# A change to a kernel

A Trainium2 kernel in raw Bass. Each change is traced through the code before it is run; then its result is given, and at the end why.

## The inputs

From the reference program:

~~~python
kernel_name = 'mk_vit_tower_d1_tok_img256_r4_ca8fe8'
~~~

The reference program's inputs, by name, type and shape:

~~~text
x: float32 [16, 1, 224, 224]
L0_tok_W: float32 [64, 64]
L0_tok_b: float32 [64]
L0_attn_Wk: float32 [64, 64]
L0_attn_Wq: float32 [64, 64]
L0_attn_Wv: float32 [64, 64]
L0_attn_Wlr: float32 [64, 1]
L0_attn_blr: float32 [1]
L0_attn_Ws: float32 [2, 64, 64]
L0_attn_bs: float32 [2, 64]
L0_ffn_ln1_w: float32 [64]
L0_ffn_ln2_w: float32 [64]
L0_ffn_wq: float32 [64, 64]
L0_ffn_wk: float32 [32, 64]
L0_ffn_wv: float32 [32, 64]
L0_ffn_wo: float32 [64, 64]
L0_ffn_router_w: float32 [8, 64]
L0_ffn_w1: float32 [8, 170, 64]
L0_ffn_w2: float32 [8, 64, 170]
L0_ffn_w3: float32 [8, 170, 64]
~~~

## The kernel

This version passes the check below. Parts that the changes do not touch are left out, as marked.

~~~python
from contextlib import ExitStack
import numpy as np
import concourse.bass as bass
from concourse import mybir
F32 = mybir.dt.float32
F32R = mybir.dt.float32r
BF16 = mybir.dt.bfloat16
ALU = mybir.AluOpType
ACT = mybir.ActivationFunctionType
AX = mybir.AxisListType
IMAGES = 16
SIDE = 28
TOK = SIDE * SIDE
TP = 112
NT = TOK // TP
D = 64
PATCH = 8
NH, NKV, HD = 4, 2, 16
QK = (NH + NKV) * HD
NE, HID = 8, 170
PAIRS = NE // 2
MAIN = 128
TAIL = HID - MAIN
TAIL_W = 64 + TAIL
PAIR_W = 2 * MAIN + TAIL_W
CHUNKS = [(0, 4), (4, 7)]
BANK = 512
LR, WD, MAX_ALR, EPS_ADAM = 0.001, 0.01, 0.1, 1e-8
EPS_LN, EPS_RMS, EPS_TOP = 1e-5, 1e-6, 1e-9
NEG = -1e30
Q_ROWS = 96
C_ID = 0
C_MASK = C_ID + 128
C_SELH = C_MASK + TP
C_SELL = C_SELH + 3 * 128
C_PAIR = C_SELL + 3 * 128
C_DEN = C_PAIR + PAIRS * 128
C_FOLD = C_DEN + 128
C_LOW64 = C_FOLD + 64
C_LOW32 = C_LOW64 + 1
C_MAXROW = C_LOW32 + 1
C_RANK = C_MAXROW + NH
C_HALF = C_RANK + NT * NE
C_ALL = C_HALF + NT
def shape_constants():
# ... lines 46 to 48 left out
    for out in range(3):
        for r in range(128):
            part, d = (r % 64) // 16, r % 16
            src = (out * 2 + r // 64) * HD + d
            low = part % 2 if out < 2 else part // 2
            c[src, (C_SELL if low else C_SELH) + out * 128 + r] = 1
    for p in range(PAIRS):
        for r in range(128):
# ... lines 57 to 63 left out
    c[32:64, C_LOW32] = -1
    for h in range(NH):
        c[64 + h, C_MAXROW + h] = -1
    c[:, C_RANK:C_RANK + NT * NE] = np.tile(np.arange(NE, 0, -1), NT)
# ... lines 68 to 72 left out
    cos = np.tile(np.cos(emb).T, (NH + NKV, 1))
    sin = np.tile((np.sin(emb) * sign).T, (NH + NKV, 1))
    return c, np.stack([cos, sin], 1).astype(np.float32)
class Image:
    def __init__(self, patch, hx_row, h, x1, xt, at, a1, ke, xc, sq, sg, si, sp1, sp2, dp, dz, dz1, st, bank):
        self.patch, self.hx_row, self.h, self.x1, self.xt, self.at = patch, hx_row, h, x1, xt, at
        self.a1, self.ke, self.xc, self.sq, self.sg, self.si = a1, ke, xc, sq, sg, si
        self.sp1, self.sp2, self.dp, self.dz, self.dz1, self.st = sp1, sp2, dp, dz, dz1, st
        self.bank = bank
class Steps:
    def __init__(self, eng, sem):
        self.eng, self.sem, self.start, self.n, self.base = eng, sem, 0, 0, 0
    def round(self, i, per):
        self.n, self.base = 0, self.start + i * per
    def link(self, ins):
        self.n += 1
        ins.then_inc(self.sem, 1)
        self.eng.wait_ge(self.sem, self.base + self.n)
def vit_block(nc, A):
    ctx = ExitStack()
    with ctx:
        def sb(name, shape, dt=F32):
            return ctx.enter_context(nc.sbuf_tensor(name, shape, dt))
        def sem(name):
            return ctx.enter_context(nc.semaphore(name))
# ... lines 98 to 112 left out
        NA = 2 * QK + NKV * HD
        NB = NE
# ... lines 115 to 125 left out
        hx_store = nc.dram_tensor("hx_store", (TP, IMAGES, 2 * NT * D), F32, kind="Internal").ap()
# ... lines 127 to 148 left out
        xd2 = sb("xd2", [TP, NT, 2, D])
        xd = sb("xd", [TP, NT, 2, D])
        xh = sb("xh", [128, TOK], F32R)
        xs = sb("xs", [128, TOK], F32R)
        xm = sb("xm", [128, TOK], F32R)
        xmh = sb("xmh", [128, TOK], F32R)
        qk = sb("qk", [QK, TOK])
        qkh = sb("qkh", [QK, TOK], F32R)
        qkl = sb("qkl", [QK, TOK], F32R)
        qx = sb("qx", [Q_ROWS, NH, TOK], F32R)
        kx = sb("kx", [Q_ROWS, NKV, TOK], F32R)
        v1 = sb("v1", [TP, NT, NKV, 32])
        mx = sb("mx", [TP, NT, 32])
        pt = sb("pt", [128, 2, NH, TOK])
        mraw = pt[:].rearrange("p a h n -> p (a h n)")[:, 0:2 * PAIRS * PAIR_W]
        rden = sb("rden", [TP, NT, NH])
        ke2 = sb("ke2", [TP, NT, D + 2])
        yn = sb("yn", [128, TOK])
        qk_sin = yn[0:QK, :]
        rt = sb("rt", [TP, 8, NT, NE])
        wt = sb("wt", [TP, NT, 40])
        wth = xmh[0:40, :]
        wts = sb("wts", [40, TOK], F32R)
        bw = sb("bw", [128, 2, 448])
        su = sb("su", [128, 2, 448])
# ... lines 174 to 180 left out
        IM = []
# ... lines 182 to 192 left out
        P = ctx.enter_context(nc.psum_tensor("P", [128, 8, BANK], F32))
        flat = P[:, :, :].rearrange("p b n -> p (b n)")
        def tiles(b):
            return P[0:TP, b, 0:NT * D].rearrange("p (t f) -> p t f", f=D)
        def tok_cols(c):
            t0, t1 = CHUNKS[c]
            return slice(t0 * TP, t1 * TP)
        def width(c):
            return (CHUNKS[c][1] - CHUNKS[c][0]) * TP
        def is_image(i, which):
            return isinstance(i, int) and i == which
        def in_turn(*stages):
            order, stages = stages[0], list(stages[1:])
            for which in order:
                next(stages[which], None)
            for stage in stages:
                for _ in stage:
                    pass
        def second_pass(eng, memory, prepare, maxima, scores, after, route, experts, finish):
            none = lambda: iter(())
            in_scores = [0, 1, 0, 2, 0, 2, 0, 2, 0, 2, 2, 3, 0, 2, 3, 0, 2, 3, 0, 3, 0, 3, 0, 3, 0, 3, 0]
            in_experts = [0, 1, 0, 1, 0, 2, 0, 1, 0, 2, 0, 1, 2, 0, 1, 2, 0, 2, 0, 2, 0, 2, 0, 3, 3, 0, 3, 3, 0, 3, 0, 3, 0, 3, 0, 3, 0, 3, 0, 3, 0, 3, 0, 3, 3, 0, 3, 0, 3, 3, 0, 3, 0, 3, 3, 0, 3, 0, 3, 0, 3, 0, 3, 0, 3, 0, 3, 0, 3, 0, 3, 0, 3]
            def round_(i, first=False, second=False, last=False):
                in_turn(in_scores, scores(i), none() if first or second else finish(i - 2),
                        none() if last else memory(i + 1), none() if first else route(i - 1))
                in_turn(in_experts, none() if first else experts(i - 1), after(i),
                        none() if last else prepare(i + 1), none() if last else maxima(i + 1))
            for stage in (memory, prepare, maxima):
                in_turn([], stage(0))
            round_(0, first=True)
            round_(1, second=True)
            with eng.Fori(2, IMAGES - 1) as i:
                round_(i)
            round_(IMAGES - 1, last=True)
            in_turn([], finish(IMAGES - 2))
            for stage in (route, experts, finish):
                in_turn([], stage(IMAGES - 1))
        names = """loaded set_done weights_split wz0_ps wproj_ready dve_steps
            nws_ready wz_ps wqproj_ready hx_back hx_free pre_ps ar_ready a1_used
            xd_ready xd_ps xh_ready xs_ready qk_ps v_saved rope_done qkh_ready qkl_ready spread_ps qx_zero
            smax_ps smax_read mxt_ps mrow_act mrow_dve st_ps exp_done diag_done pv_ps pv_saved den_ps
            yn_ready rden_ready rdent_ps wo_ps logit_ps logit_read exp_r wt_ready wt_ps wth_ready wts_ready bw_ps
            bw_saved h1_ps h3_ps hh_ready y_ps z_ready z_added fold_ps out_ready out_sent
            pool_set waited tanh_z tanh_z2 rope_read rows0_ready rows1_ready held post_steps pre_steps route_steps z2_used wo_used rest_ready
            rstd_post rstd_pre silu_done var_post var_pre xd2_ps xd2_ready xm_ready xmh_ready""".split()
        S = {n: sem(n) for n in names}
        in_first = """patch_in patch_used h_ps h_saved var_ready rstd_ready x1_ready hx_stored xt_ps xt_ready proj_ps
            keys_saved alr_ready si1_ready slope1_ready a1_ready values_read z2_ps sig2 si2_ready
            dz2_ready da_ps dz1_ready grad_ps dve_steps grads_summed pool_steps""".split()
        S1 = [{n: sem(f"{n}_{s}") for n in in_first} for s in range(2)]
        def first_pass(eng, image):
            with eng.Fori(0, IMAGES // 2) as r:
                in_turn([0, 1] * 10, image(r, 0), image(r, 1))
# ... lines 246 to 270 left out
            def hx_in(i):
                sp.wait_ge(S["hx_free"], i + 1)
                sp.dma_start(hx_row,
                             hx_store[:, bass.ds(i, 1), :].rearrange("p a n -> p (a n)")).then_inc(S["hx_back"], 16)
            def result_out(i):
                sp.wait_ge(S["out_ready"], i + 2)
                sp.dma_start(A["out"][:, bass.ds(i * NT, NT), :], res[:]).then_inc(S["out_sent"], 16)
# ... lines 278 to 285 left out
        N_LOADS = 19
        @block.gpsimd
        def _(pool):
            setting = Steps(pool, S["pool_set"])
            settings = [(v1[:], 0.0), (mx[:], 0.0), (wt[:], 0.0), (gacc[:], 0.0),
                        (kx[64:96, :, :].bitcast(F32), 1.0), (wproj[:, 193:194], 0.0),
                        (v1[:, :, :, HD:HD + 1], 1.0)]
            for m in IM:
# ... lines 294 to 300 left out
            def image(r, s):
                m, S = IM[s], S1[s]
                pool.wait_ge(S["var_ready"], r + 1)
                nc.gpsimd.tensor_tensor(m.st[:, 3, :], m.st[:, 2, :], half, ALU.pow).then_inc(S["rstd_ready"], 1)
                yield
                yield
                pool.wait_ge(S["si1_ready"], r + 1)
                nc.gpsimd.tensor_tensor(m.sp1, m.si, m.sg, ALU.mult).then_inc(S["pool_steps"], 1)
                nc.gpsimd.tensor_tensor(m.sq, m.si, m.sg, ALU.add).then_inc(S["pool_steps"], 1)
                pool.wait_ge(S["pool_steps"], 2 + 2 * r)
                nc.gpsimd.tensor_tensor(m.sp1, m.sq, m.sp1, ALU.subtract).then_inc(S["slope1_ready"], 1)
                yield
            first_pass(pool, image)
            def rstd(stats, asked, given, count):
                pool.wait_ge(S[asked], count)
                nc.gpsimd.tensor_tensor(stats[:, 3, :], stats[:, 2, :], half, ALU.pow).then_inc(S[given], 1)
                pool.wait_ge(S[given], count)
            def memory(i):
                for k in range(4):
                    yield
                rstd(st, "var_pre", "rstd_pre", 2 * i + 1)
                yield
                rstd(st, "var_pre", "rstd_pre", 2 * i + 2)
                yield
            def prepare(i):
                pool.wait_ge(S["xd_ps"], 2 * i + 1)
                pool.sem_inc(S["waited"], 1)
                nc.gpsimd.memset(qx[64:96, :, :].bitcast(F32), 0.0).then_inc(S["qx_zero"], 1)
                pool.wait_ge(S["qx_zero"], i + 1)
                yield
            def maxima(i):
                yield
            def scores(i):
                for n, (kb, q0, q1) in enumerate(PIECES):
                    if q0 == kb * TP:
                        for hp in range(2):
                            pool.wait_ge(S["exp_done"], i * 22 + 2 * n + hp + 1)
                            pool.sem_inc(S["waited"], 1)
                            d = pt[0:TP, kb % 2, 2 * hp:2 * hp + 2, kb * TP:(kb + 1) * TP]
                            nc.gpsimd.affine_select(out=d, in_=d, compare_op=ALU.is_ge, fill=0.0, base=0,
                                                    pattern=[[0, 2], [1, TP]], channel_multiplier=-1
                                                    ).then_inc(S["diag_done"], 1)
                    yield
            def after(i):
                for k in range(3):
                    yield
                rstd(st2, "var_post", "rstd_post", i + 1)
                yield
            def route(i):
                yield
            def finish(i):
                yield
            def experts(j):
                for n in range(27):
                    if n % 3 == 2 and n > 2:
                        g = n // 3 - 1
                        c, p = g // PAIRS, g % PAIRS
                        w, cols = width(c), tok_cols(c)
                        if p == 0:
                            yield
                            continue
                        pool.wait_ge(S["z_ready"], 8 * j + g + 1)
                        before = zz[:, 0, 0:w] if p == 1 else zacc[:, cols]
                        ins = nc.gpsimd.tensor_tensor(zacc[:, cols], before, zz[:, g % 2, 0:w], ALU.add)
                        ins.then_inc(S["z_added"], 2 if p == 1 else 1)
                        pool.wait_ge(S["z_added"], 8 * j + g + 1)
                    yield
            second_pass(pool, memory, prepare, maxima, scores, after, route, experts, finish)
        @block.tensor
        def _(pe):
            mm = nc.tensor.matmul
            def transposes(src, rows, b, ready):
                pe.sem_inc(S["waited"], 1)
                for c, (t0, t1) in enumerate(CHUNKS):
                    for t in range(t0, t1):
                        last = nc.tensor.transpose(P[0:rows, b + c, (t - t0) * TP:(t - t0 + 1) * TP],
                                                   src(t), ident[0:TP, 0:TP])
                    last.then_inc(ready, 1)
            pe.wait_ge(S["loaded"], 16 * N_LOADS)
            pe.wait_ge(S["set_done"], 1)
            mm(P[0:D, 0, 0:D], wk_t[:], ws[0:D, 0, :], start=True, stop=True).then_inc(S["wz0_ps"], 1)
            pe.wait_ge(S["wproj_ready"], 1)
            def tiled(b, lhs, rhs, ready):
                for t in range(NT):
                    last = mm(P[0:TP, b, t * D:(t + 1) * D], lhs(t), rhs, start=True, stop=True)
                last.then_inc(ready, 1)
            def image(r, s):
# ... lines 388 to 427 left out
            pe.wait_ge(S["nws_ready"], 1)
            mm(P[0:D, 0, 0:D], wq_t[:], nws[0:D, 0, :], start=True, stop=True).then_inc(S["wz_ps"], 1)
            pe.wait_ge(S["wqproj_ready"], 1)
            pe.wait_ge(S["weights_split"], 1)
            pe.sem_inc(S["hx_free"], 1)
            def turned(src):
                return lambda t: src[:, t, :, :].rearrange("p a f -> p (a f)")
            def memory(i):
                pe.wait_ge(S["hx_back"], 16 * i + 16)
                transposes(lambda t: x1[:, t, :], D, 4, S["pre_ps"])
                yield
                pe.wait_ge(S["ar_ready"], 4 * i + 2)
                for t in range(NT):
                    last = mm(flat[0:TP, 4 * BANK + t * 128:4 * BANK + t * 128 + 128], xt[:, t * TP:(t + 1) * TP],
                              wqproj[:], start=True, stop=True)
                last.then_inc(S["pre_ps"], 1)
                yield
                pe.wait_ge(S["a1_used"], i + 1)
                transposes(lambda t: a1[:, t, 0:D], D, 4, S["pre_ps"])
                yield
                pe.wait_ge(S["ar_ready"], 4 * i + 4)
                tiled(4, lambda t: at[:, t * TP:(t + 1) * TP], nws[:, 1, :], S["pre_ps"])
                yield
                pe.wait_ge(S["z2_used"], i + 1)
                yield
            def prepare(i):
# ... lines 454 to 461 left out
                for c in range(2):
                    if c == 1:
                        pe.wait_ge(S["rope_read"], 2 * i + 1)
                    for k in range(2):
                        for w in (wah, wal):
                            last = mm(P[0:QK, k, 0:width(c)], w[:, k * QK:(k + 1) * QK],
                                      xs[:, tok_cols(c)], start=(w is wah), stop=(w is wal))
                    last.then_inc(S["qk_ps"], 1)
                    yield
                pe.wait_ge(S["rope_read"], 2 * i + 2)
                for t in range(NT):
                    for w in (wah, wal):
                        last = mm(P[0:TP, 0, t * 32:(t + 1) * 32], xs[:, t * TP:(t + 1) * TP], w[:, 2 * QK:],
                                  start=(w is wah), stop=(w is wal))
                last.then_inc(S["qk_ps"], 1)
# ... lines 477 to 479 left out
                for o in range(3):
                    for c in range(2):
                        if o:
                            pe.wait_ge(S["rows0_ready" if c == 0 else "rows1_ready"], 3 * i + o)
                        mm(P[:, c, 0:width(c)], sel[0:QK, o, :], qkh[:, tok_cols(c)], start=True, stop=False)
                        mm(P[:, c, 0:width(c)], sel[0:QK, 3 + o, :], qkl[:, tok_cols(c)], start=False,
                           stop=True).then_inc(S["spread_ps"], 1)
                    yield
            def maxima(i):
                pe.wait_ge(S["qx_zero"], i + 1)
                pe.wait_ge(S["rows0_ready"], 3 * i + 3)
                pe.wait_ge(S["rows1_ready"], 3 * i + 3)
                for qt in range(NT):
                    for h in range(NH):
                        n = qt * NH + h
                        o = (n % 2) * BANK if qt < 4 else 0
                        if n >= 2:
                            pe.wait_ge(S["smax_read"], 28 * i + n - (1 if qt < 4 else 0))
                        keys = (qt + 1) * TP
                        for k0 in range(0, keys, BANK):
                            k1 = min(keys, k0 + BANK)
                            diag = max(k0, qt * TP)
                            mm(flat[0:TP, o + k0:o + k1], qx[:, h, qt * TP:keys], kx[:, h // 2, k0:k1],
                               start=True, stop=diag >= k1)
                            if diag < k1:
                                last = mm(flat[0:TP, o + diag:o + k1], idb[:],
                                          maskb[:, diag - qt * TP:k1 - qt * TP], start=False, stop=True)
                        last.then_inc(S["smax_ps"], 1)
                        if qt >= 4 or h % 2:
                            yield
            def scores(i):
                pe.wait_ge(S["smax_read"], 28 * i + 28)
                for c, (t0, t1) in enumerate(CHUNKS):
                    for t in range(t0, t1):
                        last = mm(P[64:96, c, (t - t0) * TP:(t - t0 + 1) * TP], mx[:, t, :], ident[0:TP, 0:TP],
                                  start=True, stop=True)
                    last.then_inc(S["mxt_ps"], 1)
                pe.wait_ge(S["mrow_act"], 4 * i + 4)
                pe.wait_ge(S["mrow_dve"], 4 * i + 4)
                def weights(n):
                    kb, q0, q1 = PIECES[n]
                    for hp in range(2):
                        m = 2 * n + hp
                        if m >= 2:
                            pe.wait_ge(S["exp_done"], 22 * i + m - 1)
                        for j in range(2):
                            last = mm(P[0:TP, (m % 2) * 2 + j, 0:q1 - q0], kx[:, hp, kb * TP:(kb + 1) * TP],
                                      qx[:, 2 * hp + j, q0:q1], start=True, stop=True)
                        last.then_inc(S["st_ps"], 1)
                def values(n):
                    kb, q0, q1 = PIECES[n]
                    pe.wait_ge(S["exp_done"], 22 * i + 2 * n + 2)
                    if q0 == kb * TP:
                        pe.wait_ge(S["diag_done"], 14 * i + 2 * kb + 2)
                    c = q0 >= 448
                    for h in range(NH):
                        last = mm(P[32 * h:32 * h + 32, 6 + c, q0 - 448 * c:q1 - 448 * c], v1[:, kb, h // 2, :],
                                  pt[0:TP, kb % 2, h, q0:q1], start=(kb == 0), stop=(kb == (6 if c else 3)))
                    last.then_inc(S["pv_ps"], 1)
                weights(0)
                yield
                if not is_image(i, 0):
                    pe.wait_ge(S["out_ready"], i)
                for n in range(1, len(PIECES) + 1):
                    if n < len(PIECES):
                        weights(n)
                    values(n - 1)
                    yield
            def after(i):
                pe.wait_ge(S["pv_saved"], 2 * i + 2)
                for t in range(NT):
                    last = mm(P[0:TP, 0, t * NH:(t + 1) * NH], pv[:, t * TP:(t + 1) * TP],
                              con[:, C_DEN:C_DEN + NH], start=True, stop=True)
                last.then_inc(S["den_ps"], 1)
                yield
                pe.wait_ge(S["rden_ready"], i + 1)
# ... lines 556 to 562 left out
            def route(i):
                pe.wait_ge(S["xd2_ready"], i + 1)
                transposes(turned(xd2), 128, 4, S["xd2_ps"])
                yield
                pe.wait_ge(S["xm_ready"], 2 * i + 2)
                for t in range(NT):
                    for w in (wrh, wrl):
                        last = mm(P[0:TP, 4, t * NE:(t + 1) * NE], xm[:, t * TP:(t + 1) * TP], w[:],
                                  start=(w is wrh), stop=(w is wrl))
                last.then_inc(S["logit_ps"], 1)
                for k in range(4):
                    yield
                pe.wait_ge(S["wt_ready"], i + 1)
                transposes(lambda t: wt[:, t, :], 40, 4, S["wt_ps"])
                yield
                pe.wait_ge(S["wts_ready"], 2 * i + 2)
                yield
            def experts(j):
                def up(n):
                    c, p, k = n // 12, n // 3 % 4, n % 3
                    m = TAIL_W if k == 2 else MAIN
                    for b, ready, freed in ((2, "h1_ps", "silu_done"), (4, "h3_ps", "hh_ready")):
                        if n >= 2:
                            pe.wait_ge(S[freed], 24 * j + n - 1)
                        o = p * PAIR_W + k * MAIN + (b // 4) * PAIRS * PAIR_W
                        for w in (wmh, wml):
                            last = mm(P[0:m, b + n % 2, 0:width(c)], w[:, o:o + m], xm[:, tok_cols(c)],
                                      start=(w is wmh), stop=(w is wml))
                        last.then_inc(S[ready], 1)
                def down(g):
                    c, p = g // 4, g % 4
                    w = width(c)
                    if g >= 1:
                        pe.wait_ge(S["bw_saved"], 8 * j + g)
                    mm(P[:, 7, 0:w], selp[:, p, :], wts[:, tok_cols(c)], start=True,
                       stop=True).then_inc(S["bw_ps"], 1)
                    pe.wait_ge(S["hh_ready"], 24 * j + 3 * g + 3)
                    if g >= 1:
                        pe.wait_ge(S["z_ready"], 8 * j + g)
                    for e in range(2):
                        mm(P[64 * e:64 * e + 64, 6, 0:w], w2[:, 3 * p + e, :], hh[:, g % 2, e, 0:w], start=True,
                           stop=False)
                    for e in range(2):
                        last = mm(P[64 * e:64 * e + 64, 6, 0:w], w2[64 * e:64 * e + TAIL, 3 * p + 2, :],
                                  hh[64 * e:64 * e + TAIL, g % 2, 2, 0:w], start=False, stop=True)
                    last.then_inc(S["y_ps"], 1)
                for n in range(26):
                    if n < 24:
                        up(n)
                    if n % 3 == 1 and n > 1:
                        down(n // 3 - 1)
                    yield
            def finish(j):
                pe.wait_ge(S["z_added"], 8 * j + 8)
                for t in range(NT):
                    last = mm(P[0:TP, 6, t * D:(t + 1) * D], zacc[:, t * TP:(t + 1) * TP],
                              con[:, C_FOLD:C_FOLD + 64], start=True, stop=True)
                last.then_inc(S["fold_ps"], 1)
                yield
            second_pass(pe, memory, prepare, maxima, scores, after, route, experts, finish)
        @block.scalar
        def _(act):
            copy = lambda out, in_: nc.scalar.activation(out, in_, ACT.Copy)
            def evacuate(dst, rows, b, ps, ready, i, per, n):
                for c in range(2):
                    act.wait_ge(S[ps], i * per + n + c)
                    copy(dst[0:rows, tok_cols(c)], P[0:rows, b + c, 0:width(c)]).then_inc(S[ready], 1)
            act.wait_ge(S["set_done"], 1)
            def image(r, s):
                m, S = IM[s], S1[s]
                b = m.bank
                def evacuate(dst, n):
                    for c in range(2):
                        act.wait_ge(S["xt_ps"], 6 * r + n + c)
                        copy(dst[0:D, tok_cols(c)], P[0:D, b + c, 0:width(c)]).then_inc(S["xt_ready"], 1)
# ... lines 638 to 644 left out
                act.wait_ge(S["proj_ps"], r + 1)
                pr = flat[0:TP, b * BANK:b * BANK + NT * 256].rearrange("p (t f) -> p t f", f=256)
                nc.scalar.activation(m.sg, pr[:, :, 0:D], ACT.Sigmoid)
                copy(m.ke[:, :, 0:D], pr[:, :, D:2 * D]).then_inc(S["keys_saved"], 1)
# ... lines 649 to 659 left out
            def memory(i):
                evacuate(xt, D, 4, "pre_ps", "ar_ready", i, 6, 1)
                yield
                act.wait_ge(S["pre_ps"], 6 * i + 3)
                zq = flat[0:TP, 4 * BANK:4 * BANK + NT * 128].rearrange("p (t f) -> p t f", f=128)
                nc.scalar.activation(sg[:], zq[:, :, 0:D], ACT.Tanh, scale=0.5).then_inc(S["tanh_z"], 1)
                yield
                evacuate(at, D, 4, "pre_ps", "ar_ready", i, 6, 4)
                yield
                act.wait_ge(S["pre_ps"], 6 * i + 6)
                nc.scalar.activation(sg[:], tiles(4), ACT.Tanh, scale=0.5).then_inc(S["tanh_z2"], 1)
                yield
            def spread_rows(o, c):
                dst, first = kx if o == 2 else qx, 0 if o == 2 else 2 * o
                copy(dst[0:64, first, tok_cols(c)], P[0:64, c, 0:width(c)])
                return copy(dst[0:64, first + 1, tok_cols(c)], P[64:128, c, 0:width(c)])
# ... lines 676 to 689 left out
                    for c, taken in enumerate(("rows0_ready", "rows1_ready")):
                        act.wait_ge(S["spread_ps"], 6 * i + 2 * o + c + 1)
                        spread_rows(o, c).then_inc(S[taken], 1)
                    yield
            def maxima(i):
                yield
            def scores(i):
                act.wait_ge(S["mxt_ps"], 2 * i + 1)
                for h in range(NH):
                    nc.scalar.activation(qx[64:96, h, tok_cols(0)], P[64:96, 0, 0:width(0)], ACT.Copy,
                                         scale=con[64:96, C_MAXROW + h:C_MAXROW + h + 1]
                                         ).then_inc(S["mrow_act"], 1)
                for n, (kb, q0, q1) in enumerate(PIECES):
                    if kb >= 2:
                        act.wait_ge(S["pv_ps"], 11 * i + first_piece(kb - 1))
                    for hp in range(2):
                        m = 2 * n + hp
                        act.wait_ge(S["st_ps"], 22 * i + m + 1)
                        b = (m % 2) * 2
                        nc.scalar.activation(pt[0:TP, kb % 2, 2 * hp:2 * hp + 2, q0:q1],
                                             P[0:TP, b:b + 2, 0:q1 - q0], ACT.Exp,
                                             scale=float(HD) ** -0.5).then_inc(S["exp_done"], 1)
                    yield
                act.wait_ge(S["pv_ps"], 11 * i + 11)
                for c in range(2):
                    copy(pv[:, tok_cols(c)], P[:, 6 + c, 0:width(c)]).then_inc(S["pv_saved"], 1)
            def after(i):
                yield
            def route(i):
                evacuate(xmh, 128, 4, "xd2_ps", "xmh_ready", i, 2, 1)
                yield
                act.wait_ge(S["logit_read"], i + 1)
                nc.scalar.activation(rt[:, 1, :, :], rt[:, 0, :, :], ACT.Exp).then_inc(S["exp_r"], 1)
                for k in range(4):
                    yield
                evacuate(wth, 40, 4, "wt_ps", "wth_ready", i, 2, 1)
                yield
            def finish(i):
                yield
            def experts(j):
                for n in range(26):
                    if n < 24:
                        w = width(n // 12)
                        r = TAIL_W if n % 3 == 2 else MAIN
                        act.wait_ge(S["h1_ps"], 24 * j + n + 1)
                        if n >= 2:
                            act.wait_ge(S["hh_ready"], 24 * j + n - 1)
                        nc.scalar.activation(su[0:r, n % 2, 0:w], P[0:r, 2 + n % 2, 0:w],
                                             ACT.Silu).then_inc(S["silu_done"], 1)
                    if n % 3 == 1 and n > 1:
                        g = n // 3 - 1
                        w = width(g // 4)
                        act.wait_ge(S["bw_ps"], 8 * j + g + 1)
                        if g >= 2:
                            act.wait_ge(S["z_ready"], 8 * j + g - 1)
                        copy(bw[:, g % 2, 0:w], P[:, 7, 0:w]).then_inc(S["bw_saved"], 1)
                    yield
            second_pass(act, memory, prepare, maxima, scores, after, route, experts, finish)
        @block.vector
        def _(dve):
            V = nc.vector
            chain = Steps(dve, S["dve_steps"])
            link = chain.link
            def over_tiles(s, n=D):
                return s.unsqueeze(2).broadcast_to([TP, NT, n])
            def variance(src, centre, var, link, st, sq, xc=None):
                if centre:
                    link(V.reduce_sum(st[:, 0, :], src, axis=AX.X))
                    link(V.scalar_tensor_tensor(xc, over_tiles(st[:, 0, :]), -1.0 / D, src, ALU.mult, ALU.add))
                    src = xc
                link(V.tensor_tensor(sq, src, src, ALU.mult))
                link(V.reduce_sum(st[:, 5, :], sq, axis=AX.X))
                V.tensor_scalar(st[:, 2, :], st[:, 5, :], 1.0 / D, EPS_LN if centre else EPS_RMS, ALU.mult,
                                ALU.add).then_inc(var, 1)
# ... lines 764 to 841 left out
            def twice(dup, src, stats, ready):
                V.tensor_tensor(dup[:], src.unsqueeze(2).broadcast_to([TP, NT, 2, D]),
                                stats[:, 3, :].unsqueeze(2).unsqueeze(3).broadcast_to([TP, NT, 2, D]),
                                ALU.mult).then_inc(ready, 1)
            def low_parts(dst, high, low, b, given, ready, i):
                r = dst.shape[0]
                for c in range(2):
                    dve.wait_ge(S[given], 2 * i + c + 1)
                    V.scalar_tensor_tensor(dst[:, tok_cols(c)], high[:, tok_cols(c)].bitcast(F32),
                                           con[0:r, low:low + 1], P[0:r, b + c, 0:width(c)], ALU.mult,
                                           ALU.add).then_inc(S[ready], 1)
# ... lines 853 to 855 left out
            def memory(i):
                pre.round(i, D_MEMORY)
                yield
                zq = flat[0:TP, 4 * BANK:4 * BANK + NT * 128].rearrange("p (t f) -> p t f", f=128)
                dve.wait_ge(S["tanh_z"], i + 1)
                pre.link(V.scalar_tensor_tensor(sq[:], sg[:], 1.0, zq[:, :, 0:D], ALU.add, ALU.mult))
                V.scalar_tensor_tensor(a1[:, :, 0:D], sq[:], 0.5, zq[:, :, D:], ALU.mult,
                                       ALU.add).then_inc(S["a1_used"], 1)
                dve.wait_ge(S["a1_used"], i + 1)
                pre.link(V.tensor_tensor(h2[:], a1[:, :, 0:D], h_in, ALU.add))
                dve.sem_inc(S["hx_free"], 1)
                yield
                yield
                dve.wait_ge(S["tanh_z2"], i + 1)
                V.scalar_tensor_tensor(sq[:], sg[:], 1.0, tiles(4), ALU.add, ALU.mult).then_inc(S["z2_used"], 1)
                dve.wait_ge(S["z2_used"], i + 1)
                pre.link(V.scalar_tensor_tensor(h2[:], sq[:], 0.5, h2[:], ALU.mult, ALU.add))
                yield
                variance(h2[:], True, S["var_pre"], pre.link, st, sq[:], xc[:])
                yield
                dve.wait_ge(S["rstd_pre"], 2 * i + 1)
                pre.link(V.tensor_tensor(x2[:], xc[:], over_tiles(st[:, 3, :]), ALU.mult))
                variance(x2[:], False, S["var_pre"], pre.link, st, sq[:])
                yield
                dve.wait_ge(S["rstd_pre"], 2 * i + 2)
                twice(xd, x2[:], st, S["xd_ready"])
                assert pre.n == D_MEMORY, pre.n
                yield
# ... lines 884 to 888 left out
                    V.tensor_tensor(qk[:, tok_cols(c)], P[0:QK, 0, 0:width(c)], rope[:, 0, tok_cols(c)], ALU.mult)
                    V.tensor_tensor(qk_sin[:, tok_cols(c)], P[0:QK, 1, 0:width(c)], rope[:, 1, tok_cols(c)],
                                    ALU.mult).then_inc(S["rope_read"], 1)
                    yield
                dve.wait_ge(S["rope_read"], 2 * i + 2)
                V.tensor_tensor(qk[:], qk[:], qk_sin[:], ALU.add).then_inc(S["rope_done"], 1)
                dve.wait_ge(S["qkh_ready"], i + 1)
                V.tensor_tensor(qkl[:], qk[:], qkh[:].bitcast(F32), ALU.subtract).then_inc(S["qkl_ready"], 1)
                yield
                for o in range(3):
                    yield
            def maxima(i):
                for qt in range(NT):
                    for h in range(NH):
                        n = qt * NH + h
                        dve.wait_ge(S["smax_ps"], 28 * i + n + 1)
                        o = (n % 2) * BANK if qt < 4 else 0
                        V.reduce_max(mx[:, qt, h:h + 1], flat[0:TP, o:o + (qt + 1) * TP],
                                     axis=AX.X).then_inc(S["smax_read"], 1)
                        if qt >= 4 or h % 2:
                            yield
            def scores(i):
                dve.wait_ge(S["mxt_ps"], 2 * i + 2)
                for h in range(NH):
                    V.tensor_scalar(qx[64:96, h, tok_cols(1)], P[64:96, 1, 0:width(1)],
                                    con[64:96, C_MAXROW + h:C_MAXROW + h + 1], None,
                                    ALU.mult).then_inc(S["mrow_dve"], 1)
                yield
                if not is_image(i, 0):
                    sum_up(i - 1)
                V.tensor_copy(h2_held[:], h2[:])
                V.tensor_copy(x2_held[:], x2[:]).then_inc(S["held"], 1)
                dve.wait_ge(S["held"], i + 1)
                yield
            rank = con[0:TP, C_RANK:C_RANK + NT * NE].rearrange("p (t e) -> p t e", e=NE)
            def after(i):
                post.round(i, D_AFTER)
                link = post.link
                dve.wait_ge(S["den_ps"], i + 1)
                link(V.reciprocal(rden[:], P[0:TP, 0, 0:NT * NH].rearrange("p (t h) -> p t h", h=NH)))
                V.tensor_copy(xd2[:].rearrange("p t a (b n) -> p t (a b) n", n=32),
                              rden[:].unsqueeze(3).broadcast_to([TP, NT, NH, 32])).then_inc(S["rden_ready"], 1)
                yield
                for c in range(2):
# ... lines 933 to 946 left out
            def sum_up(i):
                V.tensor_tensor(rest[:], h2_held[:], x2_held[:], ALU.add).then_inc(S["rest_ready"], 1)
                dve.wait_ge(S["rest_ready"], i + 1)
            def route(i):
                low_parts(xm, xmh, C_LOW64, 4, "xmh_ready", "xm_ready", i)
                yield
                router.round(i, D_ROUTER)
                link = router.link
                dve.wait_ge(S["logit_ps"], i + 1)
                lg = P[0:TP, 4, 0:NT * NE].rearrange("p (t e) -> p t e", e=NE)
                link(V.reduce_max(st2[:, 0, :], lg, axis=AX.X))
                V.tensor_tensor(rs(0), lg, over_tiles(st2[:, 0, :], NE), ALU.subtract).then_inc(S["logit_read"], 1)
                yield
                dve.wait_ge(S["exp_r"], i + 1)
                link(V.reduce_sum(st2[:, 1, :], rs(1), axis=AX.X))
                link(V.reciprocal(st2[:, 1, :], st2[:, 1, :]))
                link(V.tensor_tensor(rs(1), rs(1), over_tiles(st2[:, 1, :], NE), ALU.mult))
                src = rs(1)
                for k in range(2):
                    link(V.reduce_max(st2[:, 4 + k, :], src, axis=AX.X))
                    link(V.tensor_tensor(rs(3), src, over_tiles(st2[:, 4 + k, :], NE), ALU.is_equal))
                    link(V.tensor_tensor(rs(3), rs(3), rank, ALU.mult))
                    link(V.reduce_max(st2[:, 6, :], rs(3), axis=AX.X))
                    link(V.tensor_tensor(rs(4 + k), rank, over_tiles(st2[:, 6, :], NE), ALU.is_equal))
                    if k == 0:
                        link(V.scalar_tensor_tensor(rs(2), rs(4), -2.0, rs(1), ALU.mult, ALU.add))
                        src = rs(2)
                    yield
                link(V.tensor_tensor(rs(5), rs(5), rs(4), ALU.add))
                link(V.tensor_tensor(rs(1), rs(1), rs(5), ALU.mult))
                link(V.reduce_sum(st2[:, 6, :], rs(1), axis=AX.X))
                link(V.tensor_scalar(st2[:, 6, :], st2[:, 6, :], EPS_TOP, None, ALU.add))
                link(V.reciprocal(st2[:, 6, :], st2[:, 6, :]))
                link(V.tensor_tensor(wt[:, :, 0:NE], rs(1), over_tiles(st2[:, 6, :], NE), ALU.mult))
                V.tensor_copy(wt[:, :, 32:40], wt[:, :, 0:NE]).then_inc(S["wt_ready"], 1)
                yield
                low_parts(wts, wth, C_LOW32, 4, "wth_ready", "wts_ready", i)
                assert router.n == D_ROUTER, router.n
                yield
            def experts(j):
                if is_image(j, IMAGES - 1):
                    sum_up(j)
                for n in range(27):
                    m = n - 1
                    if 0 <= m < 24:
                        w = width(m // 12)
                        r = TAIL_W if m % 3 == 2 else MAIN
                        g = m // 3
                        dve.wait_ge(S["silu_done"], 24 * j + m + 1)
                        dve.wait_ge(S["h3_ps"], 24 * j + m + 1)
                        if g >= 2:
                            dve.wait_ge(S["y_ps"], 8 * j + g - 1)
                        V.tensor_tensor(hh[0:r, g % 2, m % 3, 0:w], su[0:r, m % 2, 0:w],
                                        P[0:r, 4 + m % 2, 0:w], ALU.mult).then_inc(S["hh_ready"], 1)
                    if n % 3 == 2 and n > 2:
                        g = n // 3 - 1
                        w = width(g // 4)
                        dve.wait_ge(S["y_ps"], 8 * j + g + 1)
                        dve.wait_ge(S["bw_saved"], 8 * j + g + 1)
                        if g >= 2:
                            dve.wait_ge(S["z_added"], 8 * j + g - 1)
                        V.tensor_tensor(zz[:, g % 2, 0:w], bw[:, g % 2, 0:w], P[:, 6, 0:w],
                                        ALU.mult).then_inc(S["z_ready"], 1)
                    yield
            def finish(j):
                dve.wait_ge(S["fold_ps"], j + 1)
                dve.wait_ge(S["out_sent"], j * 16 + 16)
                V.tensor_tensor(res[:], rest[:], tiles(6), ALU.add).then_inc(S["out_ready"], 1)
                dve.wait_ge(S["out_ready"], j + 2)
                yield
            second_pass(dve, memory, prepare, maxima, scores, after, route, experts, finish)
PIECES = [(kb, q0, q1) for kb in range(NT)
          for q0, q1 in (((kb * TP, 448), (448, TOK)) if kb < 4 else ((kb * TP, TOK),))]
def first_piece(kb):
    return next(n for n, p in enumerate(PIECES) if p[0] == kb)
# ... lines 1022 to 1061 left out
def kernel(**inputs):
    import concourse.bacc as bacc
    from concourse.bass_utils import run_bass_kernel_spmd
    arrays = lay_out(**{k: np.asarray(v) for k, v in inputs.items()})
    nc = bacc.Bacc("TRN2", target_bir_lowering=False, num_devices=1)
    aps = {k: nc.dram_tensor(f"in_{k}", v.shape, F32, kind="ExternalInput").ap() for k, v in arrays.items()}
    out = nc.dram_tensor("out_tokens", (IMAGES * TOK, D), F32, kind="ExternalOutput").ap()
    aps["out"] = out.rearrange("(t p) f -> p t f", p=TP)
    vit_block(nc, aps)
    r = run_bass_kernel_spmd(nc, [{f"in_{k}": v for k, v in arrays.items()}], core_ids=[0])
    return r.results[0]["out_tokens"].reshape(IMAGES, TOK, D)
~~~

## The check

Each version is built for the chip and then run in the instruction-level simulator with its race detector on. The run must end, and the outputs must be finite and agree with the reference within bounds. A version can fail by a data race, a semaphore race, a deadlock, NaN or inf, wrong values, a read of memory that it has not written, or a refusal by the build. The simulator fills memory that was never written with NaN and refuses most reads of bytes that still belong to an earlier tile. The race detector takes semaphore waits and drains, with what follows from them, as order. Queue order serves between TensorE's matmuls and transposes, except in the row-tile case below; on another engine it does not order a compute instruction's write after an earlier compute instruction's read, whatever the distance. It also counts as data races, when nothing orders them, two engines on one PSUM bank and 32-partition quadrant, reads included; two matmuls from different row tiles of one tiling mode into one bank and quadrant; and two Pool instructions in which different Q7 cores both read or both write the same 16 partitions, the cores being counted from each operand's start partition. A wait on an engine's compute instruction covers its earlier compute instructions. Most reads of SBUF or PSUM bytes last written under another tensor's name are refused, padding included.

## Change 1, to the kernel above

~~~diff
--- before.py
+++ after.py
@@ -25,6 +25,7 @@
 PAIR_W = 2 * MAIN + TAIL_W
 CHUNKS = [(0, 4), (4, 7)]
 BANK = 512
+FILLS = sum(-(-(qt + 1) * TP // BANK) for qt in range(NT)) * NH
 LR, WD, MAX_ALR, EPS_ADAM = 0.001, 0.01, 0.1, 1e-8
 EPS_LN, EPS_RMS, EPS_TOP = 1e-5, 1e-6, 1e-9
 NEG = -1e30
@@ -158,6 +159,7 @@
         qx = sb("qx", [Q_ROWS, NH, TOK], F32R)
         kx = sb("kx", [Q_ROWS, NKV, TOK], F32R)
         v1 = sb("v1", [TP, NT, NKV, 32])
+        mx2 = sb("mx2", [TP, NT - 4, NH])
         mx = sb("mx", [TP, NT, 32])
         pt = sb("pt", [128, 2, NH, TOK])
         mraw = pt[:].rearrange("p a h n -> p (a h n)")[:, 0:2 * PAIRS * PAIR_W]
@@ -210,8 +212,8 @@
                     pass
         def second_pass(eng, memory, prepare, maxima, scores, after, route, experts, finish):
             none = lambda: iter(())
-            in_scores = [0, 1, 0, 2, 0, 2, 0, 2, 0, 2, 2, 3, 0, 2, 3, 0, 2, 3, 0, 3, 0, 3, 0, 3, 0, 3, 0]
-            in_experts = [0, 1, 0, 1, 0, 2, 0, 1, 0, 2, 0, 1, 2, 0, 1, 2, 0, 2, 0, 2, 0, 2, 0, 3, 3, 0, 3, 3, 0, 3, 0, 3, 0, 3, 0, 3, 0, 3, 0, 3, 0, 3, 0, 3, 3, 0, 3, 0, 3, 3, 0, 3, 0, 3, 3, 0, 3, 0, 3, 0, 3, 0, 3, 0, 3, 0, 3, 0, 3, 0, 3, 0, 3]
+            in_scores = [0,1,0,2,0,2,0,2,0,2,2,3,0,2,3,0,2,3,0,3,0,3,0,3,0,3,0,3,0]
+            in_experts = [0, 1, 0, 1, 0, 2, 1, 1, 0, 2, 0, 0, 2, 0, 1, 2, 0, 2, 0, 2, 0, 2, 0, 3, 3, 0, 3, 3, 0, 3, 0, 0, 3, 0, 3, 0, 3, 3, 0, 3, 0, 3, 0, 3, 3, 0, 3, 0, 3, 3, 0, 3, 0, 3, 3, 0, 3, 0, 3, 0, 3, 0, 3, 3, 0, 3, 0, 0, 3, 0, 3, 0, 3]
             def round_(i, first=False, second=False, last=False):
                 in_turn(in_scores, scores(i), none() if first or second else finish(i - 2),
                         none() if last else memory(i + 1), none() if first else route(i - 1))
@@ -230,7 +232,7 @@
         names = """loaded set_done weights_split wz0_ps wproj_ready dve_steps
             nws_ready wz_ps wqproj_ready hx_back hx_free pre_ps ar_ready a1_used
             xd_ready xd_ps xh_ready xs_ready qk_ps v_saved rope_done qkh_ready qkl_ready spread_ps qx_zero
-            smax_ps smax_read mxt_ps mrow_act mrow_dve st_ps exp_done diag_done pv_ps pv_saved den_ps
+            smax_ps smax_read max_ready mxt_ps mrow_act mrow_dve st_ps exp_done diag_done pv_ps pv_saved den_ps
             yn_ready rden_ready rdent_ps wo_ps logit_ps logit_read exp_r wt_ready wt_ps wth_ready wts_ready bw_ps
             bw_saved h1_ps h3_ps hh_ready y_ps z_ready z_added fold_ps out_ready out_sent
             pool_set waited tanh_z tanh_z2 rope_read rows0_ready rows1_ready held post_steps pre_steps route_steps z2_used wo_used rest_ready
@@ -331,6 +333,7 @@
             def maxima(i):
                 yield
             def scores(i):
+                yield
                 for n, (kb, q0, q1) in enumerate(PIECES):
                     if q0 == kb * TP:
                         for hp in range(2):
@@ -489,31 +492,33 @@
                 pe.wait_ge(S["qx_zero"], i + 1)
                 pe.wait_ge(S["rows0_ready"], 3 * i + 3)
                 pe.wait_ge(S["rows1_ready"], 3 * i + 3)
+                f = 0
                 for qt in range(NT):
                     for h in range(NH):
-                        n = qt * NH + h
-                        o = (n % 2) * BANK if qt < 4 else 0
-                        if n >= 2:
-                            pe.wait_ge(S["smax_read"], 28 * i + n - (1 if qt < 4 else 0))
                         keys = (qt + 1) * TP
                         for k0 in range(0, keys, BANK):
+                            if f >= 2:
+                                pe.wait_ge(S["smax_read"], FILLS * i + f - 1)
                             k1 = min(keys, k0 + BANK)
                             diag = max(k0, qt * TP)
-                            mm(flat[0:TP, o + k0:o + k1], qx[:, h, qt * TP:keys], kx[:, h // 2, k0:k1],
-                               start=True, stop=diag >= k1)
+                            o = (f % 2) * BANK - k0
+                            last = mm(flat[0:TP, o + k0:o + k1], qx[:, h, qt * TP:keys], kx[:, h // 2, k0:k1],
+                                      start=True, stop=diag >= k1)
                             if diag < k1:
                                 last = mm(flat[0:TP, o + diag:o + k1], idb[:],
                                           maskb[:, diag - qt * TP:k1 - qt * TP], start=False, stop=True)
-                        last.then_inc(S["smax_ps"], 1)
+                            last.then_inc(S["smax_ps"], 1)
+                            f += 1
                         if qt >= 4 or h % 2:
                             yield
             def scores(i):
-                pe.wait_ge(S["smax_read"], 28 * i + 28)
+                pe.wait_ge(S["max_ready"], i + 1)
                 for c, (t0, t1) in enumerate(CHUNKS):
                     for t in range(t0, t1):
                         last = mm(P[64:96, c, (t - t0) * TP:(t - t0 + 1) * TP], mx[:, t, :], ident[0:TP, 0:TP],
                                   start=True, stop=True)
                     last.then_inc(S["mxt_ps"], 1)
+                yield
                 pe.wait_ge(S["mrow_act"], 4 * i + 4)
                 pe.wait_ge(S["mrow_dve"], 4 * i + 4)
                 def weights(n):
@@ -575,7 +580,6 @@
                 pe.wait_ge(S["wt_ready"], i + 1)
                 transposes(lambda t: wt[:, t, :], 40, 4, S["wt_ps"])
                 yield
-                pe.wait_ge(S["wts_ready"], 2 * i + 2)
                 yield
             def experts(j):
                 def up(n):
@@ -584,6 +588,8 @@
                     for b, ready, freed in ((2, "h1_ps", "silu_done"), (4, "h3_ps", "hh_ready")):
                         if n >= 2:
                             pe.wait_ge(S[freed], 24 * j + n - 1)
+                        elif n == 0 and b == 4:
+                            pe.wait_ge(S["wts_ready"], 2 * j + 2)
                         o = p * PAIR_W + k * MAIN + (b // 4) * PAIRS * PAIR_W
                         for w in (wmh, wml):
                             last = mm(P[0:m, b + n % 2, 0:width(c)], w[:, o:o + m], xm[:, tok_cols(c)],
@@ -699,6 +705,7 @@
                     nc.scalar.activation(qx[64:96, h, tok_cols(0)], P[64:96, 0, 0:width(0)], ACT.Copy,
                                          scale=con[64:96, C_MAXROW + h:C_MAXROW + h + 1]
                                          ).then_inc(S["mrow_act"], 1)
+                yield
                 for n, (kb, q0, q1) in enumerate(PIECES):
                     if kb >= 2:
                         act.wait_ge(S["pv_ps"], 11 * i + first_piece(kb - 1))
@@ -898,15 +905,21 @@
                 for o in range(3):
                     yield
             def maxima(i):
+                f = 0
                 for qt in range(NT):
                     for h in range(NH):
-                        n = qt * NH + h
-                        dve.wait_ge(S["smax_ps"], 28 * i + n + 1)
-                        o = (n % 2) * BANK if qt < 4 else 0
-                        V.reduce_max(mx[:, qt, h:h + 1], flat[0:TP, o:o + (qt + 1) * TP],
-                                     axis=AX.X).then_inc(S["smax_read"], 1)
+                        keys = (qt + 1) * TP
+                        for k0 in range(0, keys, BANK):
+                            dve.wait_ge(S["smax_ps"], FILLS * i + f + 1)
+                            o = (f % 2) * BANK
+                            part = mx2[:, qt - 4, h:h + 1] if k0 else mx[:, qt, h:h + 1]
+                            V.reduce_max(part, flat[0:TP, o:o + min(keys - k0, BANK)],
+                                         axis=AX.X).then_inc(S["smax_read"], 1)
+                            f += 1
                         if qt >= 4 or h % 2:
                             yield
+                dve.wait_ge(S["smax_read"], FILLS * i + FILLS)
+                V.tensor_tensor(mx[:, 4:NT, 0:NH], mx[:, 4:NT, 0:NH], mx2[:], ALU.max).then_inc(S["max_ready"], 1)
             def scores(i):
                 dve.wait_ge(S["mxt_ps"], 2 * i + 2)
                 for h in range(NH):
~~~

### Trace

1. The hunks, in order.
- Constant `FILLS`: from `TP`, `NT`, `NH` and `BANK`.
- `mx2`: SBUF, [112, 3, 4] F32, 48 bytes per partition.
- `in_scores` gains `3,0`; `in_experts` is reordered.
- New semaphore `max_ready`.
- Pool `scores`: a leading `yield`.
- PE `maxima`: one fill per 512-key chunk, alternating PSUM banks 0 and 1, counted by `smax_ps`/`smax_read`.
- PE `scores`: waits `max_ready`; a `yield` follows the transposes.
- PE `route` loses its `wts_ready` wait; PE `up(0)` gains it before the bank 4 write.
- ACT `scores`: a `yield` after the four row writes.
- DVE `maxima`: per-fill reductions into `mx` or `mx2`, then a merge.

2. Is `FILLS` the real trip count? Keys are 112, 224, 336, 448, 560, 672, 784, so there are 1,1,1,1,2,2,2 chunks: 10, times 4 heads = 40. PE increments `smax_ps` once per chunk, and DVE increments `smax_read` once per chunk. Both count 40 per image. The constant is defined below `TP`, `NT`, `NH` and `BANK`. The old 28 was one per (qt, h), so it rightly disappears.

3. PE fill addresses, with `o = (f % 2) * BANK - k0`.
- f=0 (qt 0, h 0): k0=0, o=0, columns 0:112 of bank 0.
- f=16 (qt 4, h 0): k0=0, bank 0, columns 0:512; diag=448, mask columns 0:64 into 448:512.
- f=17: k0=512, o=512-512=0, so flat 512:560, bank 1 columns 0:48; diag=512, mask 64:112.
- f=39 (qt 6, h 3): k0=512, o=0, flat 512:784, diag=672, mask 0:112 at flat 672:784.

When qt is 5 and k0=0, diag=560 is not below k1=512, so no mask matmul runs. `last = mm(...)` now names the main matmul there, and `last.then_inc(S["smax_ps"], 1)` counts the right instruction. Every fill lies in one bank. The first matmul starts the group and the mask adds onto written columns, as the Trainium skill's PSUM page requires of an accumulation group.

4. Can PE overwrite a bank still being reduced? Fill f reuses the bank of fill f-2, whose read is number f-1. The wait is `FILLS * i + f - 1`. For f=2 it is 40i+1, for f=17 it is 40i+16, for f=39 it is 40i+38. Each is exact. PE may write bank 1 while DVE reads bank 0, which are different banks. For f=0 and 1 the earlier readers of banks 0 and 1 are ACT and DVE in `prepare`, covered by the `rows0_ready` and `rows1_ready` waits at 3i+3.

5. DVE reads `flat[0:TP, o:o + min(keys - k0, BANK)]` with o=(f%2)*512. At f=17 this is 512:560 and at f=39 it is 512:784, matching step 3. Each wait is `FILLS * i + f + 1`. Could PE's two-fill segment block? In the qt≥4 segments fill 18 needs 40i+17 reads, and DVE has made that read in the segment before. No cycle.

6. Are all bytes of `mx2` written before the merge? k0=512 occurs for qt 4, 5, 6 and each h: 12 writes to indices [0..2, 0..3], the whole of what `mx2[:]` reads. `dve.wait_ge(S["smax_read"], FILLS * i + FILLS)` orders all 40 reductions before the merge. Its operands are [112, 3, 4], SBUF, F32, all from partition 0, so quadrants agree. The output coincides exactly with the first input. The max of the two chunk maxima is the row maximum.

7. Does PE read merged values? The merge increments `max_ready` once per image, and PE waits `i + 1`; before `scores(i)` the merges are for images 0..i, so i+1. That wait covers earlier DVE reads of banks 0 and 1, so the transposes into P[64:96, 0:2] are ordered. DVE code after the last `yield` runs either at a further turn or in the draining loop of `in_turn`, before the next round in both cases.

8. Is next image's write to `mx2` ordered after the merge's read, both on DVE? Queue order does not serve. The chain is merge → `max_ready` → PE transposes → `mxt_ps` → `dve.wait_ge(S["mxt_ps"], 2 * i + 2)`, then the next `maxima`. The same chain orders writes of `mx` after the PE reads.

9. Shifted `scores` segments. PE: s0 transposes, s1 `weights(0)`, s2 `weights(1)` and `values(0)`, up to s12 `values(10)`. ACT: s0 rows, s1 piece 0, s11 piece 10, s12 the `pv` copies. Pool: s0 empty, s1 piece 0. DVE is unchanged: s0 rows, s1 holds. Thirteen zeros now stand in `in_scores`.
- `values(0)` in s2 needs exps and diagonals from s1 on ACT and Pool.
- PE's `finish(i-2)` now precedes `weights(0)`; it touches bank 6, not banks 0-3.
- `out_ready` ≥ i in s2 comes from DVE `finish(i-2)`, before s1 there.
- DVE s1 copies `h2` before memory turn m1 changes it, since the order is s1, m0, s2, m1.
- m4 (`z2_used`) still precedes r0, so banks 4 and 5 pass from `memory` to `route` as intended.

No wait points to a later segment.

10. The moved `wts_ready` wait. Who still reads banks 4 and 5 when `up(0)` begins? ACT's `wth` copies and DVE's `low_parts(wts, ...)`. `up(0)` first writes bank 2, whose last exp readers PE covered through `exp_done` 22i+22 in `values(10)`. Then it waits `2 * j + 2` before bank 4; bank 5 follows in `up(1)`. The count matches two increments per image. `xm` was awaited in `route` through `xm_ready`. `down(0)`, the first reader of `wts`, follows at n=4. ACT's next write of `xmh` waits `xd2_ps`, issued by PE after this wait, so the read of `wth` stays ordered. Closed.

11. `in_experts`. The new start is e0,a0,e1,a1,e2,p0,a2,a3,e3,p1,e4,e5,p2,e6,a4,p3. The order inside each stage is kept, and p0,a2,p1 keep their mutual order; a3 moves ahead of p1. `prepare` still has seven turns before the first `maxima` turn. a0, which waits `pv_saved`, precedes e4, where bank 6 and 7 are overwritten. DVE p1 overwrites `yn` only after `qk_ps`. Pool a3 waits `var_post`, which belongs to `after` itself. Some of `after` and `prepare` is left out, so what a3 holds on PE and DVE cannot be fully checked; no printed line makes a3 depend on p1 or e3.

12. Resources: 81+54 = 135 named semaphores become 136, below the 256 on the core, of which some are reserved, with any unprinted ones not counted. `mx2` is 48 bytes; the full sum cannot be formed.

13. No fault was found. The riskiest new access is the rewrite of `mx2` by DVE in the next image, closed by `max_ready` and the `mxt_ps` wait; next comes the bank 4 write, closed by the `elif` wait. The residual doubt is the reordering around unprinted `after` lines. The forecast is a pass.

Verdict before the run: it passes the check (chance of passing: 88 in 100).

### Result

The version passed the check.

## Why change 1 passed

A near version failed with a data race:

~~~text
PsumBankConflict: PSUM bank conflict (core 0): Activation READ(P) and the earlier PE WRITE(P) both use PSUM bank 4, partitions 0-31, and nothing orders them: the earlier instruction is PE instruction #1453 and engine Activation is only synchronized with PE instructions through #1441.
Prior Instruction I-1383 :  PE Matmult out=[dt.float32@P_set+2384:[[4096, 128], [1, 112]]] in=[dt.float32@con_set:[[1781, 112], [1, 112]], dt.float32@xd2_set+384:[[896, 112], [1, 128]]] start_tensor_calc=True stop_tensor_calc=True is_transpose=True tile_size=(128, 128) tile_position=(0, 0)  update:S[xd2_ps]++1
[cut]
~~~

From that version to this one:

~~~diff
--- before.py
+++ after.py
@@ -213,5 +213,5 @@
         def second_pass(eng, memory, prepare, maxima, scores, after, route, experts, finish):
             none = lambda: iter(())
-            in_scores = [0, 1, 0, 2, 0, 2, 0, 3, 2, 0, 2, 2, 0, 2, 3, 0, 3, 2, 3, 0, 0, 3, 0, 3, 0, 3, 0, 3, 0]
+            in_scores = [0,1,0,2,0,2,0,2,0,2,2,3,0,2,3,0,2,3,0,3,0,3,0,3,0,3,0,3,0]
             in_experts = [0, 1, 0, 1, 0, 2, 1, 1, 0, 2, 0, 0, 2, 0, 1, 2, 0, 2, 0, 2, 0, 2, 0, 3, 3, 0, 3, 3, 0, 3, 0, 0, 3, 0, 3, 0, 3, 3, 0, 3, 0, 3, 0, 3, 3, 0, 3, 0, 3, 3, 0, 3, 0, 3, 3, 0, 3, 0, 3, 0, 3, 0, 3, 3, 0, 3, 0, 0, 3, 0, 3, 0, 3]
             def round_(i, first=False, second=False, last=False):
~~~

The weakest place is the hand-over of PSUM banks 4 and 5 from `memory` to `route`, which only the turn order in `in_scores` arranges. PE's `route` opens with `pe.wait_ge(S["xd2_ready"], i + 1)` and transposes into bank 4; that wait covers no reader of `memory`'s results. The passing list runs five memory turns before the first 3. The fifth holds `pe.wait_ge(S["z2_used"], i + 1)`, raised by DVE after reading bank 4 and after waiting on `tanh_z2`.

The near list puts the first 3 after two memory turns. PE then issues `route`'s transposes after the `zq` matmuls, before that wait. The printed prior instruction is such a transpose: `xd2_set+384`, output `P_set+2384` (2048 + 336: bank 4, t = 3), `update:S[xd2_ps]++1`. The Activation read is cut off; likely it is the tanh of `zq`, ordered only by `pre_ps`. Between come 4 matmuls of `weights(2)`, 4 of `values(1)` and 4 transposes: 12, as from #1441 to #1453. The `exp_done` values PE awaits there come from before that tanh.

The rule is in the check and the Trainium skill's PSUM page: two engines on one bank and quadrant need order. The two lists are the only difference.

On a chip. No chip run of this version is shown, and a pass in the simulator leaves that open.

The trace in hindsight. The forecast was right. Step 9 decided it: "m4 (`z2_used`) still precedes r0", which holds, with five 2s before the first 3. Step 13 ranked the `mx2` rewrite as riskiest instead; that access is closed as step 8 says. Recounted and agreeing: 40 fills, waits 40i+1, 40i+16 and 40i+38, 13 zeros, 7 `prepare` turns, 81+54 semaphores. Step 11 rests partly on left-out lines of `after` and `prepare`, and step 4 on left-out lines of `prepare`; the pass settles both doubts for the simulator.

To carry over. When a change reorders interleaved stages that share PSUM banks, count the turns by hand and check that the wait freeing a bank is issued on the writing engine before the next stage's first write to it.
